# A change to a kernel

A Trainium2 kernel in raw Bass. Each change is traced through the code before it is run; then its result is given, and at the end why.

## The inputs

The reference program's inputs, by name, type and shape:

~~~text
x: float32 [16, 512, 128]
adj: float32 [512, 512]
L0_gnn_alpha_train: float32 [512]
L0_gnn_w: float32 [128, 128]
L0_gnn_d: float32 [128]
L0_gnn_fc_in_w: float32 [128, 128]
L0_gnn_fc_in_b: float32 [128]
L0_ffn_router_w: float32 [8, 128]
L0_ffn_w1: float32 [8, 128, 128]
L0_ffn_b1: float32 [8, 128]
L0_ffn_w2: float32 [8, 128, 128]
L0_ffn_b2: float32 [8, 128]
~~~

## The kernel

This version passes the check below. Parts that the changes do not touch are left out, as marked.

~~~python
import concourse.bass as bass
from concourse import mybir
from contextlib import ExitStack
from math import comb as binomial
FP32 = mybir.dt.float32
F32R = mybir.dt.float32r
I32 = mybir.dt.int32
ALU = mybir.AluOpType
ACT = mybir.ActivationFunctionType
AX = mybir.AxisListType
P = 128
STEPS = 8
# ... lines 13 to 18 left out
SLOTS = 256
def build(nc, x, adj, alpha, w, d, fc_w, fc_b, router_w, w1, b1, w2, b2, comb_rows, parted, out):
    B, N, D = x.shape
# ... lines 22 to 33 left out
    with ctx:
# ... lines 35 to 43 left out
        before = sb("before", [P, P], F32R)
# ... lines 45 to 49 left out
        w2s = sb("w2s", [P, 2, E, D], F32R)
# ... lines 51 to 90 left out
        scs = sb("scs", [P, RING, 2, N], F32R)
# ... lines 92 to 109 left out
        STREAMS, SET_TILES = [], []
        for members in SETS:
            lo = STREAMS[-1][1] if STREAMS else 0
            SET_TILES.append(2 * len(members) * T * P // SLOTS + E - 1)
            STREAMS.append((lo, lo + SET_TILES[-1]))
        TILES = STREAMS[-1][1]
        SET_OF = {g: s for s, members in enumerate(SETS) for g in members}
        SPARSE = GROUPS - 1
        CH = SLOTS // P
        tile_w1 = scs[:, 4, 0, 0:2 * D].rearrange("p (s c) -> p s c", s=2)
        tile_w2 = scs[:, 4, 0, 2 * D:4 * D].rearrange("p (s c) -> p s c", s=2)
        tile_z = scs[:, 4, 1, :].rearrange("p (s n) -> p s n", s=2)
        tile_h = scs[:, 5].rearrange("p r (s n) -> p r s n", s=2)
        work_flat = work[:, :, :].rearrange("p r n -> p (r n)")
        tile_in = work_flat[:, 0:3 * SLOTS].rearrange("p (r k c) -> p r k c", r=3, c=D)
        tile_hid = [work_flat[:, r * SLOTS:(r + 1) * SLOTS] for r in (3, 9)]
        tile_y = work_flat[:, 4 * SLOTS:6 * SLOTS].rearrange("p (r k c) -> p r k c", r=2, c=D)
        spare = work_flat[:, 6 * SLOTS:]
# ... lines 128 to 151 left out
        bank = [ctx.enter_context(nc.psum_tensor(f"bank{i}", [P, 512], FP32)) for i in range(8)]
# ... lines 153 to 178 left out
        gt_mm, gt_hi, gt_lo = sem("gt_mm"), sem("gt_hi"), sem("gt_lo")
        q_mm, q_ready = sem("q_mm"), sem("q_ready")
        y2_hi, y2_lo = sem("y2_hi"), sem("y2_lo")
        y1_mm, y1_add = sem("y1_mm"), sem("y1_add")
        y1_hi, y1_lo = sem("y1_hi"), sem("y1_lo")
        xq_ready = sem("xq_ready")
        h8_mm, x1_add = sem("h8_mm"), sem("x1_add")
        z_ready, res_ready = sem("z_ready"), sem("res_ready")
        zt_mm, zt_hi, zt_lo = sem("zt_mm"), sem("zt_hi"), sem("zt_lo")
        lg_mm, rt_own, rt_pre, rt_tanh, comb_ready = (sem(n) for n in ("lg_mm", "rt_own", "rt_pre", "rt_tanh", "comb_ready"))
        rep_mm = sem("rep_mm")
        ct_mm, ct_copied, ct_high = sem("ct_mm"), sem("ct_copied"), sem("ct_high")
        comb_stored = sem("comb_stored")
        rep_in = [sem(f"rep_in{k}") for k in range(5)]
        up_mm, gelu_done, sc_ready = sem("up_mm"), sem("gelu_done"), sem("sc_ready")
        sc_hi, down_mm = sem("sc_hi"), sem("down_mm")
        sc_lo = sem("sc_lo")
        yt_copied, ot_mm = sem("yt_copied"), sem("ot_mm")
        out_stored = [sem(f"out_stored{b}") for b in range(GB)]
        LN_OWN = T + 2
        MASKED = -3.0e38
        zeros_ready, zeroed = sem("zeros_ready"), [sem(f"zeroed{s}") for s in range(len(SETS))]
        before_ready, b2_rows_in = sem("before_ready"), sem("b2_rows_in")
        pads_ready = sem("pads_ready")
        marks_ready, place_mm, place_read = sem("marks_ready"), sem("place_mm"), sem("place_read")
        where_ready = [sem(f"where_ready{s}") for s in range(len(SETS))]
        table_ready = sem("table_ready")
        gate_ready = sem("gate_ready")
        spread = [sem(f"spread{h}") for h in range(GROUPS - 1)]
        res_stored = sem("res_stored")
        tile_loaded = [sem(f"tile_loaded{r}") for r in range(3)]
        tile_stored = [sem(f"tile_stored{r}") for r in range(2)]
        w1_ready, w2_ready = sem("w1_ready"), sem("w2_ready")
        tz_mm, tz_hi, tz_lo = sem("tz_mm"), sem("tz_hi"), sem("tz_lo")
        tu_mm, tu_gelu, th_hi, th_lo = sem("tu_mm"), sem("tu_gelu"), sem("th_hi"), sem("th_lo")
        td_mm, ty_half, ty_ready = sem("td_mm"), sem("ty_half"), sem("ty_ready")
        fetched = [sem(f"fetched{r}") for r in range(NT)]
        res_in = [sem(f"res_in{b}") for b in range(GB)]
        mix_half, mixed = sem("mix_half"), sem("mixed")
        last_add, last_stored = sem("last_add"), sem("last_stored")
        GT_BANK = [2, 3, 0, 1]
        Y1_BANK = [2, 3, 0, 1]
        REP_ITEMS = [0, 2, 6, 8, 14]
        REP_BANK, REP_PE = [3, 7], 6
        UP_BANK, SUM_BANK = [4, 5, 6], [0, 1]
        X0_SETUP = [6, 7]
        CREP_BANK, FR_BANK, V2_BANK = [1, 2, 3], [2, 0, 7], 2
        OT_BANK, CT_BANK = [2, 6], 7
        MISC = 7
        TZ_BANK, TU_BANK, TD_BANK = 4, 5, 6
        PIECES = 24
        DENSE = GROUPS + 1
        STARTS = [(3, 12), (5, 12), (7, 12), (8, 13)]
        MIXES = [(5, 0), (5, 2), (5, 14), (5, 16), (5, 19), (5, 21), (6, 9), (6, 11), (6, 18), (6, 20), (7, 14), (7, 16),
                 (7, 19), (7, 21), (8, 12), (8, 14), (8, 17), (8, 19), (8, 21), (8, 24), (8, 27), (8, 29),
                 (DENSE, 0), (DENSE, 3), (DENSE, 6), (DENSE, 9), (DENSE, 12), (DENSE, 15)]
        RES_AT = {(4, 16): 0, (5, 18): 1, (6, 12): 2, (7, 17): 3, (8, 15): 4, (8, 25): 5, (DENSE, 4): 6}
        FETCH = {4: [(0, 0, 4)], 5: [(0, 4, 8), (1, 0, 4)], 6: [(1, 4, 8), (2, 0, 4)], 7: [(2, 4, 8), (3, 0, 4)],
                 8: [(3, 4, 8), (4, 0, 8), (5, 0, 8), (6, 0, 8)]}
        ZERO_AT = {(1, 9): 1, (2, 9): 2, (2, 16): 3}
        Z_FIRST = {g: (4, 6, 8, 12) for g in range(GROUPS + 1)}
        for g in (1, 2, 3, 5, 7):
            Z_FIRST[g] = (6, 7, 9, 14)
        Z_FIRST[GROUPS] = (5, 6, 8, None)
        STEPS_AT, LOAD_AT = {}, {}
        def lay(stream, g, j):
            lo, hi = STREAMS[stream]
            LOAD_AT[(g, j - 2) if j >= 2 else (g - 1, PIECES + j - 2)] = stream
            for n in range(hi - lo + 3):
                STEPS_AT.setdefault((g, j), []).append((stream, n))
                j += 1
                if j == PIECES and g < GROUPS:
                    g, j = g + 1, 0
        for stream, (g, j) in enumerate(STARTS):
            lay(stream, g, j)
        TAIL = max([j for g, j in STEPS_AT if g == GROUPS] + [16]) + 1
        MIX_AT = {place: (n // NT, n % NT) for n, place in enumerate(MIXES)}
        LEFT = [(n // NT, n % NT // 2) for n in range(len(MIXES), NT * SPARSE) if n % 2]
        def tiles_below(count, r):
            return (count - r + 1) // 2
        def pieces(g):
            return range(TAIL) if g == GROUPS else range(PIECES) if g else range(T, PIECES)
        def steps(g, j):
            for stream, n in STEPS_AT.get((g, j), []):
                lo, hi = STREAMS[stream]
                t, u, d = lo + n, lo + n - 1, lo + n - 3
                yield stream, t if t < hi else None, u if lo <= u < hi else None, d if lo <= d else None
        def shared_banks(g):
            late = [j for k, j in STEPS_AT if k == g and j >= 17] + [j for k, j in STEPS_AT if k == g + 1 and j < 3]
            return bool(late)
        H8_BANK = {g: [2, 3, 0, 1] if shared_banks(g) else [4, 5, 6, 2] for g in range(GROUPS)}
        x_v = x.rearrange("(g b) (t p) c -> g b p t c", b=GB, p=P)
        out_v = out.rearrange("(g b) (t p) c -> g b p t c", b=GB, p=P)
        def q_tile(i):
            return (i // 2) % GB, 2 * (i // 4) + i % 2
        def mix_tile(n):
            return n % NT, n // NT
        block = ctx.enter_context(nc.Block())
        @block.sync
        def _(sp):
            sp.dma_start(alpha_rows, alpha.rearrange("(t p) -> t p", p=P)).then_inc(alpha_in, 16)
            def load_x(g):
                for b in range(GB):
                    sp.dma_start(xn[:, :, b, :], x_v[g, b]).then_inc(x_in[b], 16)
            def next_x(g):
                sp.wait_ge(x0_ready, g)
                sp.wait_ge(xg_copied, g)
                load_x(g)
            for t in range(NT):
                sp.dma_start(Lnat[:, t, :], adj[t * P:(t + 1) * P, :]).then_inc(adj_in[t], 16)
            sp.dma_start(w_raw[:, 0, :], w).then_inc(w_in, 16)
            for k, src in ((D_COL, d), (FB_COL, fc_b)):
                sp.dma_start(rows[k - NT:k - NT + 1, :], src.rearrange("(o p) -> o p", o=1)).then_inc(rows_in, 16)
            for k, src in ((B1_COL, b1), (RT_COL, router_w)):
                sp.dma_start(rows[k - NT:k - NT + E, :], src).then_inc(rows_in, 16)
            load_x(0)
            sp.dma_start(w_raw[:, 1, :], fc_w).then_inc(fc_in, 16)
            sp.wait_ge(b2_zero, 1)
            for b in range(GB):
                for k in range(4):
                    r = b * V + k * E
                    sp.dma_start(b2_raw[r:r + E, k // 2, b, :], b2).then_inc(b2_in, 16)
            next_x(1)
            sp.wait_ge(lnat_summed, 1)
            sp.dma_start(w12_raw[:, 0], w1.rearrange("e c f -> c e f")).then_inc(w12_in, 16)
            sp.dma_start(w12_raw[:, 1], w2.rearrange("e f c -> f e c")).then_inc(w12_in, 16)
            def zero(s):
                count = SET_TILES[s]
                nothing = gath[:, 0, :, :].rearrange("p k c -> p (k c)").unsqueeze(1).to_broadcast([P, count, SLOTS])
                sp.wait_ge(zeros_ready, 1)
                sp.dma_start(z_slots[s].rearrange("(p q r) c -> p q (r c)", p=P, r=SLOTS // P), nothing).then_inc(zeroed[s], 16)
            def keep_residual(h, b):
                sp.wait_ge(res_ready, GB * h + b + 1)
                sp.dma_start(res_rows[h][:, :, b, :], res[h][:, :, b, :]).then_inc(res_stored, 16)
            def load_tile(i, s):
                if i >= 3:
                    sp.wait_ge(tz_mm, i - 2)
                first = SLOTS * (i - STREAMS[s][0])
                sp.dma_start(tile_in[:, i % 3], z_slots[s][first:first + SLOTS, :].rearrange("(k p) c -> p k c", p=P)) \
                    .then_inc(tile_loaded[i % 3], 16)
            def store_tile(i, s):
                sp.wait_ge(ty_ready, i + 1)
                first = SLOTS * (i - STREAMS[s][0])
                sp.dma_start(y_slots[s][first:first + SLOTS, :].rearrange("(k p) c -> p k c", p=P), tile_y[:, i % 2]) \
                    .then_inc(tile_stored[i % 2], 16)
            def first_tiles(s):
                for h in SETS[s]:
                    sp.wait_ge(spread[h], 2 * 16 * T)
                for k in range(2):
                    load_tile(STREAMS[s][0] + k, s)
            def fetch_residual(h):
                for b in range(GB):
                    if h > 0:
                        sp.wait_ge(out_stored[b], 16 * h)
                    else:
# ... lines 334 to 341 left out
            for g in range(GROUPS + 1):
                for j in pieces(g):
                    for s, t, u, q in steps(g, j):
                        lo, hi = STREAMS[s]
                        i = t + 2 if t is not None else hi
                        if i < hi:
                            load_tile(i, s)
                        if q is not None:
# ... lines 350 to 366 left out
            def replicate(k, count, b, e):
                first = rep(b * E + e)
                dst = bass.AP(first.tensor, first.offset, [list(first.ap[0]), [N, count], [1, N]])
# ... lines 370 to 394 left out
        def _(pool):
# ... lines 396 to 423 left out
            def spread_rows(h, k):
# ... lines 425 to 429 left out
                for t in range(T):
                    nc.gpsimd.indirect_dma_start(
                        out=z_slots[s],
                        out_offset=bass.IndirectOffsetOnAxis(ap=where[:, h, k, t:t + 1], axis=0),
                        in_=z[h % 2][:, t // GB, t % GB, :], in_offset=None).then_inc(spread[h], 16)
            def fetch_rows(h, first, last):
                s = SET_OF[h]
                if first == 0:
                    for r in range(2):
                        pool.wait_ge(tile_stored[r], 16 * tiles_below(STREAMS[s][1], r))
# ... lines 440 to 442 left out
                for n in range(first, last):
# ... lines 444 to 447 left out
                    for k in range(2):
                        nc.gpsimd.indirect_dma_start(
                            out=gath[:, i % NT, k, :], out_offset=None,
                            in_=y_slots[s],
                            in_offset=bass.IndirectOffsetOnAxis(ap=where[:, h, k, t * GB + b:t * GB + b + 1], axis=0),
# ... lines 453 to 470 left out
        def _(act):
# ... lines 472 to 501 left out
                act.wait_ge(lnat_ready, t + 1)
                high(Lns[:, 0, t], Lnat[:, t, :]).then_inc(lnat_hi, 1)
            act.wait_ge(node_ready, 1)
            for t in range(NT):
                act.wait_ge(adj_in[t], 16)
                nc.scalar.activation(Lnat[:, t, :], Lnat[:, t, :], ACT.Copy,
                                     scale=node[:, 3, t:t + 1]).then_inc(adj_scaled, 1)
                if t >= 1:
                    high_natural(t - 1)
            high_natural(NT - 1)
            high_lt(0)
            high_lt(1, range(NT - 1))
            high_x0(0)
            high_lt(1, [NT - 1])
            copy_x(0)
            high_gt(0, 0, 0)
            high_gt(0, 2, 1)
            for b in range(GB):
                high_x0t(0, b, X0_SETUP[b])
            high_lt(2, [0])
            high_gt(0, 1, 2)
            high_gt(0, 3, 3)
            act.wait_ge(m_sum, BABY)
            high(M[:, 0], SK.rearrange("p (j i) c -> p j i c", i=BABY)).then_inc(m_hi, 1)
            high_lt(2, [1])
            act.wait_ge(w12_in, 32)
            for k in range(2):
                high((w1s, w2s)[k][:, 0], w12_raw[:, k]).then_inc(wsp_hi, 1)
                high_lt(2, [2 + k])
            def scale_z(h, b):
                if b == 0:
                    act.wait_ge(ln_rstd[1], 2 * h + 2)
                    if h >= 2:
                        act.wait_ge(spread[h - 2], 2 * 16 * T)
                for t in range(NT):
                    i = GB * t + b
                    last = nc.scalar.activation(z[h % 2][:, t, b, :], x1[:, t, b, :], ACT.Identity,
                                                bias=shift[:, 1, i:i + 1], scale=rstd[:, 1, i:i + 1])
                last.then_inc(z_ready, 1)
            def high_z(h, b):
                act.wait_ge(zt_mm, GB * h + b + 1)
                high(zT[:, 0, b, :], bank[MISC][:, :]).then_inc(zt_hi, 1)
            def route_tanh(h):
                act.wait_ge(rt_pre, h + 1)
                nc.scalar.activation(rm[:, 4, :], rm[:, 3, :], ACT.Tanh, scale=0.5).then_inc(rt_tanh, 1)
            expert = {}
            def tile_step(stream, t, u, d):
                if t is not None:
                    if t == STREAMS[stream][0]:
                        act.wait_ge(table_ready, stream + 1)
                    expert[t] = nc.values_load(table[0:1, t:t + 1], engines=[mybir.EngineType.Activation],
                                               min_val=0, max_val=E - 1)
                if u is not None:
                    act.wait_ge(tu_mm, u + 1)
                    if u >= 2:
                        act.wait_ge(th_lo, u - 1)
                    nc.scalar.activation(tile_hid[u % 2], bank[TU_BANK][:, 0:SLOTS], ACT.Gelu,
                                         bias=cols[:, bass.ds(expert[u] + B1_COL, 1)]).then_inc(tu_gelu, 1)
                if t is not None:
                    act.wait_ge(tz_mm, t + 1)
                    high(tile_z[:, 0, :], bank[TZ_BANK][:, 0:SLOTS]).then_inc(tz_hi, 1)
                    if t >= 1:
                        act.wait_ge(tu_mm, t)
                    nc.scalar.activation(tile_w1, w1s[:, :, bass.ds(expert[t], 1), :]
                                         .rearrange("p s o c -> p s (o c)").bitcast(FP32),
                                         ACT.Copy).then_inc(w1_ready, 1)
                if u is not None:
                    act.wait_ge(tu_gelu, u + 1)
                    high(tile_h[:, u % 2, 0, :], tile_hid[u % 2]).then_inc(th_hi, 1)
                lo, hi = STREAMS[stream]
                w = lo if d is None and u == lo + 1 else d + 1 if d is not None and d + 1 < hi else None
                if w is not None:
                    if w >= 1:
                        act.wait_ge(td_mm, w)
                    nc.scalar.activation(tile_w2, w2s[:, :, bass.ds(expert[w], 1), :]
                                         .rearrange("p s o c -> p s (o c)").bitcast(FP32),
                                         ACT.Copy).then_inc(w2_ready, 1)
            def post(g, j):
                h = g - 1
                z0, z1, lg, ps = Z_FIRST[g]
                if g > 0:
                    if j == 0 and g < GROUPS:
                        high_x0t(g, 1)
                    if j in (1, 3, 5, 7) and g < GROUPS:
                        high_gt(g, j // 2, j // 2)
                    if j == 2:
                        for b in range(GB):
                            scale_z(h, b)
                    if j in (z0, z1):
                        high_z(h, (z0, z1).index(j))
                    if j == lg + 2:
                        route_tanh(h)
                if g == GROUPS:
                    return
                if j in (11, 15):
                    p = (j - 11) // 4
                    act.wait_ge(q_ready, T * g + NT * (p + 1))
                    high(y2s[:, 0, 2 * p:2 * p + 2], Q[:, 2, 2 * p:2 * p + 2]).then_inc(y2_hi, 1)
                if j == 12 and g < SPARSE:
                    scale_x0(g + 1)
                if j == 13 and g < SPARSE:
                    high_x0(g + 1)
                if j in (18, 19):
                    for t in (2 * (j - 18), 2 * (j - 18) + 1):
                        act.wait_ge(y1_add, NT * g + t + 1)
                        high(y1s[:, 0, t], y1[:, t]).then_inc(y1_hi, 1)
                if j == 20 and g < SPARSE:
                    high_x0t(g + 1, 0)
                if j == 21 and g < SPARSE:
                    copy_x(g + 1)
            for g in range(GROUPS + 1):
                for j in pieces(g):
                    post(g, j)
                    for stream, t, u, d in steps(g, j):
                        tile_step(stream, t, u, d)
            def copy_comb():
                act.wait_ge(ct_mm, 1)
                high(comb_out, bank[CT_BANK][0:GB * V, :]).then_inc(ct_copied, 1)
                high(combT, bank[CT_BANK][0:GB * V, :]).then_inc(ct_high, 1)
            def copy_sum(b):
                act.wait_ge(down_mm, E * (b + 1))
                if b:
                    act.wait_ge(ot_mm, b)
                else:
                    act.wait_ge(ty_ready, TILES)
                high(yT[:, :], bank[SUM_BANK[b]][:, :]).then_inc(yt_copied, 1)
            def item_high(i):
                act.wait_ge(sc_ready, i + 1)
                if i >= RING:
                    act.wait_ge(down_mm, i - RING + 1)
                high(scs[:, i % RING, 0, :], scaled[:, i % 3, :]).then_inc(sc_hi, 1)
            for r in range(2):
                act.wait_ge(tile_stored[r], 16 * tiles_below(TILES, r))
            for i in range(ITEMS):
                act.wait_ge(up_mm, i + 1)
                if i >= 2:
                    act.wait_ge(sc_ready, i - 1)
                e = i % E
                nc.scalar.activation(hid[:, i % 2, :], bank[UP_BANK[i % 3]][:, :], ACT.Gelu,
                                     bias=cols[:, B1_COL + e:B1_COL + e + 1]).then_inc(gelu_done, 1)
                if i == 1:
                    copy_comb()
                if i >= 1:
# ... lines 645 to 650 left out
        def _(dve):
            v = nc.vector
            def low(dst, src, hi):
                return v.tensor_tensor(dst, src, hi.bitcast(FP32), ALU.subtract)
# ... lines 655 to 688 left out
            def low_lt(k, tiles=range(NT)):
                for a in tiles:
                    dve.wait_ge(lt_hi, NT * k + a + 1)
                    low(LT[:, k, 1, a, :], bank[4 + a][:, :], LT[:, k, 0, a, :]).then_inc(lt_lo, 1)
            def low_x0(g, b):
                dve.wait_ge(x0_hi, GB * g + b + 1)
                low(x0s[:, 1, :, b], x0[:, :, b], x0s[:, 0, :, b]).then_inc(x0_lo, 1)
            def low_x0t(g, b, at=MISC):
                dve.wait_ge(x0t_hi, GB * g + b + 1)
                low(GT[:, b, 0, 1, :], bank[at][:, :], GT[:, b, 0, 0, :]).then_inc(x0t_lo, 1)
            def low_gt(g, k, turn):
                dve.wait_ge(gt_hi, 2 * GB * g + turn + 1)
                low(GT[:, k // 2, 1 + k % 2, 1, :], bank[GT_BANK[k]][:, :],
# ... lines 702 to 719 left out
            def low_natural(t):
                dve.wait_ge(lnat_hi, t + 1)
                low(Lns[:, 1, t], Lnat[:, t, :], Lns[:, 0, t]).then_inc(lnat_lo, 1)
# ... lines 723 to 783 left out
            low(rts[:, E:C], cols[:, RT_COL:RT_COL + E], rts[:, 0:E])
# ... lines 785 to 809 left out
            low(M[:, 1], SK.rearrange("p (j i) c -> p j i c", i=BABY), M[:, 0]).then_inc(m_lo, 1)
# ... lines 811 to 829 left out
            def low_weights(k):
                dve.wait_ge(wsp_hi, k + 1)
                low((w1s, w2s)[k][:, 1], w12_raw[:, k], (w1s, w2s)[k][:, 0])
# ... lines 833 to 882 left out
            def place_start(h):
# ... lines 884 to 887 left out
                if n == 0:
                    v.tensor_scalar(place, within, 1.0 / SLOTS, None, ALU.mult)
                    v.tensor_scalar(count[:, now, :], total, 1.0 / SLOTS, None, ALU.mult).then_inc(place_read, 1)
                else:
                    v.scalar_tensor_tensor(out=place, in0=within, scalar=1.0 / SLOTS, in1=for_tokens(count[:, old, :]),
                                           op0=ALU.mult, op1=ALU.add)
                    v.scalar_tensor_tensor(out=count[:, now, :], in0=total, scalar=1.0 / SLOTS, in1=count[:, old, :],
                                           op0=ALU.mult, op1=ALU.add).then_inc(place_read, 1)
                dve.wait_ge(place_read, h + 1)
                J = (n + 1) * T * P // SLOTS
# ... lines 898 to 917 left out
                    v.tensor_tensor(moved, moved, for_tokens(fresh[:, 2, :]), ALU.mult)
                    routed(v.tensor_tensor(place, place, for_tokens(offset[:, now, :]), ALU.add))
                    routed(v.tensor_tensor(place, place, moved, ALU.add))
                else:
                    v.tensor_copy(offset[:, now, :], base)
                    routed(v.tensor_tensor(place, place, for_tokens(base), ALU.add))
            def place_rows(h):
                s = SET_OF[h]
                routed(v.tensor_tensor(chosen, rt[:, 3:5], place.unsqueeze(1).to_broadcast([P, 2, T, E]), ALU.mult))
                routed(v.tensor_reduce(slot, chosen, AX.X, ALU.add))
                v.tensor_scalar(where[:, h, :, :], slot, float(SLOTS), None, ALU.mult).then_inc(where_ready[s], 1)
            def place_table(h):
                s = SET_OF[h]
                n, now, old = state(h)
                count_q = SET_TILES[s]
                base = fresh[0:1, 1, :].unsqueeze(1).to_broadcast([1, count_q, E])
                at = num[0:1, 0:count_q].unsqueeze(2).to_broadcast([1, count_q, E])
                routed(v.tensor_tensor(ordinal[0:1, 0:count_q, :], base, at, ALU.is_le))
                routed(v.tensor_reduce(order[:, n, 0:count_q], ordinal[0:1, 0:count_q, :], AX.X, ALU.add))
                if h != SETS[s][-1]:
                    return
                mine = table[:, STREAMS[s][0]:STREAMS[s][1]]
                if n == 0:
                    v.tensor_scalar(mine, order[:, 0, 0:count_q], -1.0, None, ALU.add).then_inc(table_ready, 1)
                else:
                    v.tensor_scalar(order[:, 2, 0:count_q], order[:, 1, 0:count_q], 1.0, -float(E), ALU.is_ge, ALU.mult)
                    routed(v.scalar_tensor_tensor(out=order[:, 0, 0:count_q], in0=order[:, 0, 0:count_q], scalar=-1.0,
                                                  in1=order[:, 1, 0:count_q], op0=ALU.add, op1=ALU.add))
                    v.tensor_tensor(mine, order[:, 0, 0:count_q], order[:, 2, 0:count_q], ALU.add).then_inc(table_ready, 1)
            def route_weights(h):
                dve.wait_ge(rt_tanh, h + 1)
                v.tensor_scalar(rm[:, 5, :], rm[:, 4, :], -0.5, 0.5, ALU.mult, ALU.add)
                routed(v.tensor_scalar(rm[:, 6, :], rm[:, 4, :], 0.5, 0.5, ALU.mult, ALU.add))
                v.tensor_tensor(rt[:, 0], rt[:, 3], per_token(5), ALU.mult)
                routed(v.tensor_tensor(rt[:, 5], rt[:, 4], per_token(6), ALU.mult))
                routed(v.tensor_tensor(rt[:, 4], rt[:, 0], rt[:, 5], ALU.add))
                routed(v.tensor_copy(cc[:, :, 0:4:2, :].bitcast(F32R), twice(rt[:, 4])))
                v.tensor_copy(cc[:, :, 4, :], rt[:, 4])
                v.tensor_tensor(cc[:, :, 1:4:2, :], twice(rt[:, 4]), cc[:, :, 0:4:2, :],
                                ALU.subtract).then_inc(comb_ready, 1)
            def low_z(h, b):
                dve.wait_ge(zt_hi, GB * h + b + 1)
                low(zT[:, 1, b, :], bank[MISC][:, :], zT[:, 0, b, :]).then_inc(zt_lo, 1)
            def low_y2(g, p):
                dve.wait_ge(y2_hi, 2 * g + p + 1)
                low(y2s[:, 1, 2 * p:2 * p + 2], Q[:, 2, 2 * p:2 * p + 2],
                    y2s[:, 0, 2 * p:2 * p + 2]).then_inc(y2_lo, 1)
            def low_y1(g, t):
                dve.wait_ge(y1_hi, NT * g + t + 1)
                low(y1s[:, 1, t], y1[:, t], y1s[:, 0, t]).then_inc(y1_lo, 1)
            def add_y1(g, t):
                dve.wait_ge(y1_mm, NT * g + t + 1)
                v.tensor_tensor(y1[:, t], bank[Y1_BANK[t]][:, 0:W].rearrange("p (b c) -> p b c", c=D),
                                Q[:, 1, t], ALU.add).then_inc(y1_add, 1)
            def add_x1(g, t):
                dve.wait_ge(h8_mm, NT * g + t + 1)
                v.tensor_tensor(x1[:, t], bank[H8_BANK[g][t]][:, 0:W].rearrange("p (b c) -> p b c", c=D),
                                Q[:, 0, t], ALU.add).then_inc(x1_add, 1)
            def x1_stats(g, t):
                dve.wait_ge(x1_add, NT * g + t + 1)
                for b in range(GB):
                    ln_stats(1, g, x1, GB * t + b)
            def add_q(g, i):
                b, t = q_tile(i)
                dve.wait_ge(q_mm, T * g + i + 1)
# ... lines 983 to 988 stand in the diff
                    if d == STREAMS[stream][0]:
                        dve.wait_ge(table_ready, stream + 1)
                    e = nc.values_load(table[0:1, d:d + 1], engines=[mybir.EngineType.DVE], min_val=0, max_val=E - 1)
                    dve.wait_ge(td_mm, d + 1)
                    if d >= 2:
                        dve.wait_ge(tile_stored[d % 2], 16 * (d // 2))
# ... lines 995 to 1008 stand in the diff
                if pair % 2 == 0:
                    dve.wait_ge(res_in[pair // 2], 16 * h + 16)
                both = (2 * pair, 2 * pair + 1)
                for k in range(2):
                    if k == 1:
                        dve.wait_ge(mix_half, NT * h + pair + 1)
                    for n in both:
                        t, b = mix_tile(n)
                        if k == 0:
                            dve.wait_ge(fetched[(T * h + n) % NT], 32 * ((T * h + n) // NT) + 32)
                        i = t * GB + b
                        last = v.scalar_tensor_tensor(out=outs[:, b, t, :], in0=gath[:, n % NT, k, :],
                                                      scalar=gate[:, h, k, i:i + 1], in1=outs[:, b, t, :],
                                                      op0=ALU.mult, op1=ALU.add)
                    last.then_inc(mixed if k else mix_half, 1)
            def post(g, j):
                h = g - 1
                z0, z1, lg, ps = Z_FIRST[g]
                if g > 0 and g < GROUPS:
                    if j == 0:
                        low_x0t(g, 1)
                    if j in (1, 3, 5, 7):
                        low_gt(g, j // 2, j // 2)
                    if g < SPARSE and j in (4, 6):
                        norm_x_stats(g + 1, j // 2 - 2)
                    if g < SPARSE and j == 7:
                        ln_var(0, g + 1)
                if g < GROUPS and T <= j < 2 * T:
                    if j == T and g > 0:
                        dve.wait_ge(res_stored, 32 * g)
                    add_q(g, j - T)
                if g < GROUPS:
                    if g == 0 and j in (9, 11):
                        low_weights((j - 9) // 2)
                    if g == 0 and j == 16:
                        split_b2()
                    if j == 13:
                        low_y2(g, 0)
                    if j == 16:
                        low_y2(g, 1)
                    if g < SPARSE and j in (14, 15):
                        low_x0(g + 1, j - 14)
                    if j == 17:
                        dve.wait_ge(xg_copied, g + 1)
                        dve.wait_ge(q_ready, T * g + T)
                        v.tensor_tensor(Q[:, 0], Q[:, 0], xg[:, :, :, :], ALU.add).then_inc(xq_ready, 1)
                    if j == 18:
                        dve.wait_ge(y2_lo, 2 * g + 2)
                        add_y1(g, 0)
                        add_y1(g, 1)
                        low_y1(g, 0)
                    if j == 19:
                        add_y1(g, 2)
                        low_y1(g, 1)
                        add_y1(g, 3)
                        low_y1(g, 2)
                        low_y1(g, 3)
                    if j == 20 and g < SPARSE:
                        low_x0t(g + 1, 0)
                    if j == 22:
                        dve.wait_ge(xq_ready, g + 1)
                        add_x1(g, 0)
                        add_x1(g, 1)
                        x1_stats(g, 0)
                    if j == 23:
# ... lines 1074 to 1079 left out
                if g > 0:
# ... lines 1081 to 1095 left out
                    if ps is not None:
# ... lines 1097 to 1104 left out
            for g in range(GROUPS + 1):
                for j in pieces(g):
                    post(g, j)
                    for stream, t, u, d in steps(g, j):
                        tile_step(stream, t, u, d)
# ... lines 1110 to 1121 left out
            def item_low(i):
                dve.wait_ge(sc_hi, i + 1)
                low(scs[:, i % RING, 1, :], scaled[:, i % 3, :], scs[:, i % RING, 0, :]).then_inc(sc_lo, 1)
# ... lines 1125 to 1141 left out
        def _(pe):
# ... lines 1143 to 1166 left out
            def power_tile(k, a):
                for t in range(NT):
                    if k == 1 and a == 0:
                        pe.wait_ge(lt_lo, t + 1)
                    c = slice(a * P, (a + 1) * P)
# ... lines 1172 to 1213 left out
                times_powers(bank[FR_BANK[c]], w_raw[:, 1, :], c).then_inc(fr_mm, 1)
            pe.wait_ge(fc_in, 16)
            pe.wait_ge(crep_ready, 2)
            feature_powers(0)
            pe.wait_ge(gt_lo, 2)
            feature_powers(1)
            pe.wait_ge(crep_ready, BABY)
            nodes_product(1)
            nodes_product(3)
            pe.wait_ge(x0t_lo, GB)
            feature_powers(2)
            power_tile(2, 1)
            pe.wait_ge(m_sum, 1)
            pe.wait_ge(ones_ready, 1)
            for m in range(NT):
                for k in range(2):
                    last = pe.matmul(bank[V2_BANK][:, :], ones[:, :], LT[:, 1, k, m, :],
                                     start=(m == 0 and k == 0), stop=(m == NT - 1 and k == 1))
            last.then_inc(v2_mm, 1)
            power_tile(2, 2)
            pe.wait_ge(m_sum, BABY)
            power_tile(2, 3)
            def horner(src, banks, tiles, t, done):
                for m in tiles:
                    c = slice(t * P, (t + 1) * P)
                    last = mm3(bank[banks[t]][:, 0:W], LT[:, 2, 0, m, c], LT[:, 2, 1, m, c],
                               src[:, 0, m], src[:, 1, m], m == 0, m == NT - 1)
                if tiles[-1] == NT - 1:
                    last.then_inc(done, 1)
            def feature_product(g, i):
                b, t = q_tile(i)
                if i in (0, 2):
                    pe.wait_ge(gt_lo, 2 * GB * g + (2 * GB if g == 0 else 2 * b + 2))
                    pe.wait_ge(x0t_lo, GB * g + b + 1)
                if i >= 4:
                    pe.wait_ge(q_ready, T * g + i - 3)
                c = slice(t * P, (t + 1) * P)
                for k in range(BABY):
                    last = mm3(bank[GT_BANK[i % 4]][:, 0:BABY * D], GT[:, b, k, 0, c], GT[:, b, k, 1, c],
                               M[:, 0, :, k, :], M[:, 1, :, k, :], k == 0, k == BABY - 1)
                last.then_inc(q_mm, 1)
            def transpose_z(h, b):
                pe.wait_ge(z_ready, GB * h + b + 1)
                if b:
                    pe.wait_ge(zt_lo, GB * h + b)
                elif h < SPARSE:
                    pe.wait_ge(x0t_lo, GB * (h + 1) + GB)
                for t in range(NT):
                    last = pe.transpose(bank[MISC][:, t * P:(t + 1) * P], z[h % 2][:, t, b, :], ident[:, :])
                last.then_inc(zt_mm, 1)
            def logits(h):
                pe.wait_ge(zt_lo, GB * h + GB)
                for t in range(T):
                    for s in range(2):
                        c = slice((t // GB) * P, (t // GB + 1) * P)
                        last = pe.matmul(bank[MISC][:, t * C:(t + 1) * C], zT[:, s, t % GB, c], rts[:, :],
                                         start=(s == 0), stop=(s == 1))
                last.then_inc(lg_mm, 1)
            def count_rows(h):
                pe.wait_ge(marks_ready, h + 1)
                if h == 0:
                    pe.wait_ge(before_ready, 1)
                every = marks8[:, :, :]
                pe.matmul(bank[MISC][:, 0:T * E], before[:, :], marks[:, 1:, :], start=True, stop=False)
                pe.matmul(bank[MISC][:, 0:T * E], ones[:, :], every, start=False, stop=True)
# ... lines 1279 to 1297 stand in the diff
                    if u >= 1:
                        pe.wait_ge(tu_gelu, u)
                    mm3(bank[TU_BANK][:, 0:SLOTS], tile_w1[:, 0, :], tile_w1[:, 1, :],
                        tile_z[:, 0, :], tile_z[:, 1, :], True, True).then_inc(tu_mm, 1)
                if t is not None:
                    pe.wait_ge(tile_loaded[t % 3], 16 * (t // 3) + 16)
                    if t >= 1:
                        pe.wait_ge(tz_lo, t)
# ... lines 1306 to 1311 stand in the diff
                if g > 0:
                    if j == 0 and g < GROUPS:
                        pe.wait_ge(x0t_lo, GB * g + 1)
                        transpose_x0(1)
                    if j in (z0, z1):
                        transpose_z(h, (z0, z1).index(j))
                    if j == lg:
                        logits(h)
                    if j == ps:
                        count_rows(h)
                if g == GROUPS:
                    return
                if j < T:
                    k, half = j // 2, j % 2
                    if j == 0:
                        pe.wait_ge(x0_lo, GB * (g + 1))
                    if half == 0 and GT_BANK[k] in H8_BANK[h]:
                        pe.wait_ge(x1_add, NT * h + H8_BANK[h].index(GT_BANK[k]) + 1)
                    for t in (2 * half, 2 * half + 1):
                        nodes_product_tile(k, t)
                elif j < 2 * T:
                    feature_product(g, j - T)
                elif j < 20:
                    p = (j - 16) // 2
                    if j == 16 and g == 0:
                        pe.wait_ge(lt_lo, BABY * NT)
                    pe.wait_ge(y2_lo, 2 * g + p + 1)
                    if j == 19 and g < SPARSE:
                        pe.wait_ge(x0_ready, g + 2)
                        if g > 0:
                            pe.wait_ge(place_read, g)
                        transpose_x0(0)
                    for t in (2 * (j % 2), 2 * (j % 2) + 1):
                        if p == 0:
                            pe.wait_ge(q_ready, T * g + NT + t + 1)
                        horner(y2s, Y1_BANK, (2 * p, 2 * p + 1), t, y1_mm)
                elif j < 22:
                    pe.wait_ge(y1_lo, NT * g + j - 19)
                    for t in range(NT):
                        if j == 20:
                            pe.wait_ge(y1_add, NT * g + t + 1)
                        horner(y1s, H8_BANK[g], (j - 20,), t, h8_mm)
                else:
                    pe.wait_ge(y1_lo, NT * g + NT)
                    for t in (2 * (j - 22), 2 * (j - 22) + 1):
                        horner(y1s, H8_BANK[g], (2, 3), t, h8_mm)
            pe.wait_ge(m_lo, 1)
            pe.wait_ge(v2_read, 1)
            for g in range(GROUPS + 1):
                for j in pieces(g):
                    piece(g, j)
                    for stream, t, u, d in steps(g, j):
                        tile_step(stream, t, u, d)
            def transpose_comb():
                pe.wait_ge(comb_ready, 1)
                for t in range(NT):
                    last = pe.transpose(bank[CT_BANK][0:GB * V, t * P:(t + 1) * P],
                                        cc[:, t * GB:(t + 1) * GB, :, :].rearrange("p b k e -> p (b k e)"), ident[:, :])
                last.then_inc(ct_mm, 1)
            def transpose_out(b):
                pe.wait_ge(yt_copied, b + 1)
                for t in range(NT):
                    last = pe.transpose(bank[OT_BANK[b]][:, t * P:(t + 1) * P], yT[:, t * P:(t + 1) * P], ident[:, :])
                last.then_inc(ot_mm, 1)
            def replicate(i):
                if i >= 2:
# ... lines 1378 to 1383 left out
            pe.wait_ge(ty_ready, TILES)
            pe.wait_ge(small_ready, 1)
            for s in range(ITEMS + LAG):
# ... lines 1387 to 1401 left out
                if i >= 0:
                    b, e = i // E, i % E
                    pe.wait_ge(sc_lo, i + 1)
                    mm3(bank[SUM_BANK[b]][:, :], w2s[:, 0, e, :], w2s[:, 1, e, :],
# ... lines 1406 to 1411 left out
def kernel(**inputs):
# ... lines 1413 to 1425 left out
    D = shape[2]
    rows = [SLOTS * (2 * len(members) * 2 * N // SLOTS + E - 1) for members in SETS]
# ... lines 1428 to 1435 left out
~~~

## The check

Each version is built for the chip and then run in the instruction-level simulator with its race detector on. The run must end, and the outputs must be finite and agree with the reference within bounds. A version can fail by a data race, a semaphore race, a deadlock, NaN or inf, wrong values, a read of memory that it has not written, or a refusal by the build. The simulator fills memory that was never written with NaN and refuses most reads of bytes that still belong to an earlier tile. The race detector takes semaphore waits and drains, with what follows from them, as order. Queue order serves between TensorE's matmuls and transposes, except in the row-tile case below; on another engine it does not order a compute instruction's write after an earlier compute instruction's read, whatever the distance. It also counts as data races, when nothing orders them, two engines on one PSUM bank and 32-partition quadrant, reads included; two matmuls from different row tiles of one tiling mode into one bank and quadrant; and two Pool instructions in which different Q7 cores both read or both write the same 16 partitions, the cores being counted from each operand's start partition. A wait on an engine's compute instruction covers its earlier compute instructions. Most reads of SBUF or PSUM bytes last written under another tensor's name are refused, padding included.

## Change 1, to the kernel above

~~~diff
--- before.py
+++ after.py
@@ -983,6 +983,9 @@
                 src = bank[GT_BANK[i % 4]][:, 0:BABY * D].rearrange("p (j c) -> p j c", c=D)
                 v.tensor_tensor(Q[:, :, t, b, :], src, bias[:, t], ALU.add).then_inc(q_ready, 1)
             def tile_step(stream, t, u, d):
+                if t is not None:
+                    dve.wait_ge(tz_hi, t + 1)
+                    low(tile_z[:, 1, :], bank[TZ_BANK][:, 0:SLOTS], tile_z[:, 0, :]).then_inc(tz_lo, 1)
                 if d is not None:
                     if d == 0:
                         dve.wait_ge(b2_rows_in, 16)
@@ -995,14 +998,12 @@
                     both = bank[TD_BANK][:, :].rearrange("p (k s c) -> p s k c", k=CH, s=2)
                     v.tensor_tensor(tile_y[:, d % 2], both[:, 0],
                                     b2_rows[:, bass.ds(e, 1), :].to_broadcast([P, CH, D]), ALU.add).then_inc(ty_half, 1)
-                    dve.wait_ge(ty_half, d + 1)
-                    v.tensor_tensor(tile_y[:, d % 2], tile_y[:, d % 2], both[:, 1], ALU.add).then_inc(ty_ready, 1)
-                if t is not None:
-                    dve.wait_ge(tz_hi, t + 1)
-                    low(tile_z[:, 1, :], bank[TZ_BANK][:, 0:SLOTS], tile_z[:, 0, :]).then_inc(tz_lo, 1)
                 if u is not None:
                     dve.wait_ge(th_hi, u + 1)
                     low(tile_h[:, u % 2, 1, :], tile_hid[u % 2], tile_h[:, u % 2, 0, :]).then_inc(th_lo, 1)
+                if d is not None:
+                    dve.wait_ge(ty_half, d + 1)
+                    v.tensor_tensor(tile_y[:, d % 2], tile_y[:, d % 2], both[:, 1], ALU.add).then_inc(ty_ready, 1)
             def mix(h, pair):
                 if pair == 0:
                     dve.wait_ge(gate_ready, h + 1)
@@ -1279,19 +1280,6 @@
                 pe.matmul(bank[MISC][:, T * E:T * E + E], ones[:, :], every[:, T - 1, :], start=True, stop=True) \
                     .then_inc(place_mm, 1)
             def tile_step(stream, t, u, d):
-                if d is not None:
-                    pe.wait_ge(th_lo, d + 1)
-                    pe.wait_ge(w2_ready, d + 1)
-                    if d >= 1:
-                        pe.wait_ge(ty_ready, d)
-                    for k in range(CH):
-                        c = slice(k * P, (k + 1) * P)
-                        o = 2 * D * k
-                        pe.matmul(bank[TD_BANK][:, o:o + 2 * D], tile_h[:, d % 2, 0, c],
-                                  tile_w2.rearrange("p s c -> p (s c)"), start=True, stop=False)
-                        last = pe.matmul(bank[TD_BANK][:, o:o + D], tile_h[:, d % 2, 1, c], tile_w2[:, 0, :],
-                                         start=False, stop=True)
-                    last.then_inc(td_mm, 1)
                 if u is not None:
                     pe.wait_ge(tz_lo, u + 1)
                     pe.wait_ge(w1_ready, u + 1)
@@ -1306,6 +1294,19 @@
                     for k in range(CH):
                         last = pe.transpose(bank[TZ_BANK][:, k * P:(k + 1) * P], tile_in[:, t % 3, k, :], ident[:, :])
                     last.then_inc(tz_mm, 1)
+                if d is not None:
+                    pe.wait_ge(th_lo, d + 1)
+                    pe.wait_ge(w2_ready, d + 1)
+                    if d >= 1:
+                        pe.wait_ge(ty_ready, d)
+                    for k in range(CH):
+                        c = slice(k * P, (k + 1) * P)
+                        o = 2 * D * k
+                        pe.matmul(bank[TD_BANK][:, o:o + 2 * D], tile_h[:, d % 2, 0, c],
+                                  tile_w2.rearrange("p s c -> p (s c)"), start=True, stop=False)
+                        last = pe.matmul(bank[TD_BANK][:, o:o + D], tile_h[:, d % 2, 1, c], tile_w2[:, 0, :],
+                                         start=False, stop=True)
+                    last.then_inc(td_mm, 1)
             def piece(g, j):
                 h = g - 1
                 z0, z1, lg, ps = Z_FIRST[g]
~~~

### Trace

1. Hunks in order.
 - DVE `tile_step`, top: the `t` block (wait `tz_hi`, `low` into `tile_z[:, 1]` from TZ_BANK 4, inc `tz_lo`) moves ahead of the `d` block.
 - DVE `tile_step`, bottom: the second add into `tile_y[:, d % 2]` (wait `ty_half`, reads TD_BANK 6, inc `ty_ready`) moves behind the `u` block (wait `th_hi`, `low` into `tile_h[:, u % 2, 1]`, inc `th_lo`).
 - PE `tile_step`, removal: the `d` block (waits `th_lo`, `w2_ready`, `ty_ready`; matmuls reading `tile_h[:, d % 2]` and `tile_w2`; inc `td_mm`) leaves the front.
 - PE `tile_step`, addition: the same block comes after the `u` matmul (`tu_mm`) and the `t` transposes (`tz_mm`).

2. Indices. `steps` yields t = lo+n, u = lo+n-1, d = lo+n-3. For lo = 0: n = 0 gives t=0; n = 1 gives t=1, u=0; n = 3 gives t=3, u=2, d=0; n = 8 gives u=7, d=5. At the end, n = hi+2 gives only d = hi-1. The loop runs `hi - lo + 3` trips, so every d is reached.

3. Does the new PE order deadlock? At n = 3, PE first runs u=2. It needs `tz_lo` 3, `w1_ready` 3 and `tu_gelu` 2, all made by DVE or Act at step 2. The t=3 transpose needs `tz_lo` 3, which is step 2 again. d=0 needs `th_lo` 1 (DVE step 1) and `w2_ready` 1 (Act at step 2, where `u == lo + 1` gives w=0). `ty_ready` is not waited on at d=0; at d=1 it is from step 3. No PE wait needs a product of the same step.

4. DVE at n = 3: `tz_hi` 4 needs `tz_mm` 4, then `td_mm` 1, then `th_hi` 3. Act at n = 3 makes gelu 2 (`tu_mm` 3, `th_lo` 1), `tz_hi` 4, `w1` (`tu_mm` 3), `th_hi` 3, and only then waits `td_mm` 1 for w=1. None of these waits on a later DVE item. At the tail, n = hi+2, only d remains, and its inputs are older. No cycle appears.

5. Is `tile_z` still protected? Act writes `tile_z[:, 0]` for t after `act.wait_ge(tz_mm, t + 1)`. The transposes still follow the u = t-1 matmul on PE, and a wait covers an engine's earlier instructions. The DVE write of the low half follows `tz_hi`. The transpose into bank 4 waits `tz_lo` t, so both earlier readers are finished.

6. `tile_w2`: Act writes it after `act.wait_ge(td_mm, w)`, with w = d+1, so tile d's matmuls are complete. The explicit wait survives the move. TD_BANK: PE's d waits `ty_ready` d, which the second add still increments after its read. `tile_y`: `dve.wait_ge(ty_half, d + 1)` stands between the adds, and `low` in between touches other bytes. `tile_hid[u % 2]`: Act waits `th_lo` u-1, which covers the low of u-2.

7. `tile_h` has two slots. Who frees one? At n = 3, Act runs `high(tile_h[:, u % 2, 0, :], tile_hid[u % 2])` with u=2, slot 0. In the same step PE's d=0 matmuls read `tile_h[:, d % 2, 0, c]`, also slot 0. In general u - d = 2, so the slots always coincide.

8. Waits before that Act write at n = 3: `tu_mm` 3, `th_lo` 1, `tz_mm` 4, `tu_mm` 3, `tu_gelu` 3. Formerly `td_mm` 1's matmuls stood ahead of u=2 on PE, so `tu_mm` 3 covered them. Now both `tu_mm` 3 and `tz_mm` 4 are incremented by instructions ahead of the d=0 matmuls, and cover nothing of them.

9. Could an older wait cover them? Act's step 2 wait is for w=0, which skips `td_mm`, since `if w >= 1` is false. `act.wait_ge(td_mm, w)` with w=1 comes after the write. `th_lo` 1 comes from DVE step 1. The `post` calls between steps precede this step's PE d block, so they cannot cover it either. At n = 8 the latest Act coverage before writing slot 1 for u=7 is `td_mm` 5 (d=4 done), while d=5 reads slot 1. The hole recurs.

10. In the other direction, PE's d=0 waits `th_lo` 1 and `w2_ready` 1, neither of which follows or excludes the u=2 write. PE reads and Act writes are mutually unordered. The low half is safe: DVE waits `td_mm` d+1 before `low` into `tile_h[:, u % 2, 1]`.

11. Weighing: semaphore totals and per-producer counts are unchanged, operands are the same, and no wait cycle was found. The remaining fault is the unordered pair on SBUF `tile_h[:, slot, 0]`: the Act write for tile u against the PE read for tile u-2. It exists from the third trip after the start of the first stream. Values could also be mixed up, but the race detector should report the pair first. The forecast is a data race.

Verdict before the run: it fails with a data race (chance of passing: 3 in 100).

### Result

The version failed with a data race.

~~~text
RaceCondition: Single-core race (core 0)
WRITE(scs) without proper synchronization with prior op READ(scs) which is PE instruction #1034, but this WRITE is only synchronized with PE instructions through #1033.
Prior Instruction I-10145 :  PE Matmult wait:S[w2_ready]>=1 out=[dt.float32@bank6_set:[[512, 128], [1, 256]]] in=[dt.float32r@scs_set+4352:[[6144, 128], [1, 256]], dt.float32r@scs_set+5120:[[6144, 128], [1, 128]]] start_tensor_calc=True stop_tensor_calc=False tile_size=(128, 128) tile_position=(0, 0) 
Current Instruction I-1789 : ACT Activation wait:S[tu_gelu]>=3 out=[dt.float32r@scs_set+5120:[[6144, 128], [1, 256]]] in=[dt.float32@work_set+768:[[2560, 128], [1, 256]], 0, 1, 0] func=ActivationFunctionType.Copy  update:S[th_hi]++1
~~~

## Trying a fix

Steps 7 to 9 found this. The message's write waits `tu_gelu` 3, so u = 2; `scs_set+5120` is `tile_h[:, 0, 0]`. PE #1034 is the d = 0 matmul, one past the covered #1033. The write needs `td_mm` at u - 1.

~~~diff
--- before.py
+++ after.py
@@ -567,4 +567,6 @@
                                          ACT.Copy).then_inc(w1_ready, 1)
                 if u is not None:
+                    if u >= 2:
+                        act.wait_ge(td_mm, u - 1)
                     act.wait_ge(tu_gelu, u + 1)
                     high(tile_h[:, u % 2, 0, :], tile_hid[u % 2]).then_inc(th_hi, 1)
~~~

`td_mm` at u - 1 completes tile u - 2, the last reader of the slot, before Act overwrites it. The new risk is a cycle: PE's d block needs `w2_ready` d + 1 and `th_lo` d + 1 from earlier steps, and `tz_mm` and `tu_mm` precede it, so none appears. At a stream's start the count refers to the previous stream, whose tiles the existing wait for w = lo already demands. Moved lines elsewhere keep their waits, so a pass is likely. Chance of passing: 91 in 100.

The patched version passed the check.

The pass confirms that the added `td_mm` wait orders the overwrite after the reads and builds no deadlock in the simulator; the patched version was not run on a chip. It cures the fault and keeps every moved block. From u = 2 on, Act's high half cannot be written while the matmuls of u - 2 still run. The same wait could also stand after the wait for `tu_gelu`, directly before `high`.

## Why change 1 failed

The rule comes from the check: a wait on an engine's compute instruction covers that instruction and the engine's earlier compute instructions, and none that stand after it. Before the change PE's d block stood ahead of the u matmul, so Act's wait for `tu_mm` covered the reads of the slot without naming them.

The result on a chip could be wrong. The Trainium skill's architecture page says engines run in parallel, ordered only by semaphores, and calls unsynchronised access to the same memory a real hazard. A matmul could read tile 2's high half as tile 0's. That outcome was not run.

The trace in hindsight. Steps 7 to 9 decided it and hold: the slots coincide, the waits that used to reach the reads now stop ahead of them, and no older wait fills in. The first run stopped at the race, so it left open the absence of deadlock argued in steps 3 and 4. The patched version, which keeps the moved blocks and adds one wait, ran to the end and passed, and no second fault showed.

To carry over. When a block of instructions moves later in one engine's order, list every other engine's wait that covered its reads or writes only through a later instruction's semaphore. For each reused slot, check that a wait still reaches those accesses before the overwrite.
